# A change to a kernel

A Trainium2 kernel in raw Bass. Each change is traced through the code before it is run; then its result is given, and at the end why.

## The inputs

From the reference program:

~~~python
kernel_name = 'mk_flamingo_gated_d4_seqx_r8_0932b4'
~~~

The reference program's inputs, by name, type and shape:

~~~text
x: float32 [32, 56, 128]
ctx_1024: float32 [32, 1500, 128]
fside_1x16xSxS2_0: float32 [1, 16, 56, 1500]
mask_Bx1xSxS2_ik1: int32 [32, 1, 56, 1500]
mask_Bx1xSxS2_fk0: float32 [32, 1, 56, 1500]
g_xattn: float32 [4]
g_ffn: float32 [4]
L0_xattn_W_q: float32 [128, 128]
L0_xattn_b_q: float32 [128]
L0_xattn_W_k: float32 [128, 128]
L0_xattn_b_k: float32 [128]
L0_xattn_W_v: float32 [128, 128]
L0_xattn_b_v: float32 [128]
L0_xattn_W_o: float32 [128, 128]
L0_xattn_b_o: float32 [128]
L0_ffn_fast_b: float32 [16, 16]
L0_ffn_w_fc: float32 [512, 128]
L0_ffn_w_proj: float32 [128, 512]
L0_ffn_u: float32 [512, 16]
L0_ffn_v: float32 [16, 128]
L0_ffn_gate: float32 []
L1_xattn_w_q: float32 [128, 128]
L1_xattn_w_k: float32 [128, 128]
L1_xattn_w_v: float32 [128, 128]
L1_xattn_w_o: float32 [128, 128]
L1_ffn_gate_weight: float32 [8, 128]
L1_ffn_shared_gate_up: float32 [1876, 128]
L1_ffn_shared_down: float32 [128, 938]
L1_ffn_experts_gate_up: float32 [8, 1876, 128]
L1_ffn_experts_down: float32 [8, 128, 938]
L2_xattn_wq: float32 [128, 1024]
L2_xattn_wk: float32 [128, 1024]
L2_xattn_wv: float32 [128, 1024]
L2_xattn_wo: float32 [1024, 128]
L2_xattn_bo: float32 [128]
L2_xattn_w1: float32 [128, 512]
L2_xattn_b1: float32 [512]
L2_xattn_w2: float32 [512, 128]
L2_xattn_b2: float32 [128]
L2_xattn_ln1_g: float32 [128]
L2_xattn_ln1_b: float32 [128]
L2_xattn_ln2_g: float32 [128]
L2_xattn_ln2_b: float32 [128]
L2_ffn_router_w: float32 [8, 128]
L2_ffn_router_b: float32 [8]
L2_ffn_expert_weights: float32 [8, 128, 128]
L3_xattn_Wq: float32 [128, 128]
L3_xattn_bq: float32 [128]
L3_xattn_Wk: float32 [128, 128]
L3_xattn_bk: float32 [128]
L3_xattn_Wv: float32 [128, 128]
L3_xattn_bv: float32 [128]
L3_xattn_Wo: float32 [128, 128]
L3_xattn_bo: float32 [128]
L3_ffn_router_w: float32 [128, 8]
L3_ffn_router_b: float32 [8]
L3_ffn_expert_w: float32 [8, 128, 128]
L3_ffn_expert_b: float32 [8, 128]
~~~

## The kernel

This version passes the check below. Parts that the changes do not touch are left out, as marked.

~~~python
import itertools
import math
from contextlib import ExitStack
import numpy as np
import concourse.bass as bass
from concourse import mybir
F32 = mybir.dt.float32
I32 = mybir.dt.int32
BF16 = mybir.dt.bfloat16
ALU = mybir.AluOpType
ACT = mybir.ActivationFunctionType
AX = mybir.AxisListType
B, S, KEYS, D = 32, 56, 1500, 128
T = B * S
PAIR = 2 * S
TILES = T // PAIR
QUAD = 4 * PAIR
NQ = T // QUAD
H, DH = 16, 8
HP = H // 2
CH, KC = 12, 125
THIRD = KEYS // 3
BIG = 2.0 ** 100
LOW = -3.0e38
# ... lines 25 to 27 left out
E = 8
F1, F1C, F1K = 938, 118, 8
H2, DH2 = 16, 64
K_PART = (0, 0, 0, 1, 1, 2)
Q_PART = (0, 1, 2, 0, 1, 0)
PACKED = 16 * len(K_PART)
class Names:
    pass
def wait(eng, sem, count):
    if isinstance(count, int) and count <= 0:
        return
    eng.wait_ge(sem, count)
# ... lines 40 to 51 left out
        self.eng, self.sem, self.n = eng, sem, 0
# ... lines 53 to 57 left out
    ctx = ExitStack()
    r = Names()
    r.ctx = ctx
    r.sb = lambda n, shape, dt=F32: ctx.enter_context(nc.sbuf_tensor(f"{name}_{n}", shape, dt))
    r.ps = lambda n, shape: ctx.enter_context(nc.psum_tensor(f"{name}_{n}", shape, F32))
    sems = []
    def sem(n):
        sems.append(nc.alloc_semaphore(f"{name}_{n}"))
        return sems[-1]
# ... lines 67 to 69 left out
    r.sem = sem
# ... lines 71 to 78 left out
            def _(sp):
                sp.dma_start(g.x[:], a["x"].rearrange("(t p) d -> p t d", p=PAIR)).then_inc(loaded, 16)
                sp.dma_start(g.ident[:], a["c_ident"]).then_inc(loaded, 16)
                sp.dma_start(g.gates[:, 0:4], a["g_xattn"].partition_broadcast(PAIR)).then_inc(loaded, 16)
                sp.dma_start(g.gates[:, 4:8], a["g_ffn"].partition_broadcast(PAIR)).then_inc(loaded, 16)
                sp.wait_ge(loaded, 64)
            @block.scalar
            def _(act):
                act.wait_ge(loaded, 64)
                act.activation(g.gates[:], g.gates[:], ACT.Tanh).then_inc(tanhs, 1)
                act.wait_ge(tanhs, 1)
# ... lines 90 to 98 left out
        py = r.ps("py", [128, NQ, 512])
# ... lines 100 to 174 left out
            def _(sp):
                if out is not None:
                    if gate is not None:
                        sp.wait_ge(x_ready, NQ)
                    sp.dma_start(out.rearrange("(t p) d -> p t d", p=PAIR), g.x[:]).then_inc(stored, 16)
                    sp.wait_ge(stored, 16)
ACT_TAKES = (1, 4, 6)
DVE_TAKES = tuple(p for p in range(HP) if p not in ACT_TAKES)
HALF = KEYS // 2
QTR = KEYS // 4
V1 = 2 * DH + 1
VROW = HP * V1 + 32 - V1
def taken(by, n, p):
    return n * len(by) + sum(1 for i in by if i <= p)
def turned_attention(nc, g, name, a, w, mode):
    r = scope(nc, name)
    add = mode == "add"
    with r.ctx:
        wq, wk, wv = (r.sb(n, [D, D]) for n in ("wq", "wk", "wv"))
        wo = r.sb("wo", [D, 4, D])
        bq, bk, bo = (r.sb(n, [D, 1]) for n in ("bq", "bk", "bo"))
        bv = r.sb("bv", [128, D])
        tile_sum = r.sb("tile_sum", [128, 128])
        row_head = r.sb("row_head", [PACKED, 2])
        q_t, k_rest = g.y_t, g.xn_t[:, 0:KEYS]
        q_now = r.sb("q_now", [PACKED, 2, HP, S], BF16)
        q_blocks = r.sb("q_blocks", [PACKED, 2, HP, 2, S], BF16)
        k_parts = r.sb("k_parts", [D, 3, KEYS], BF16)
        k_packed = r.sb("k_packed", [PACKED, 2, HP, KEYS], BF16)
        ctx_t = r.sb("ctx_t", [D, 2, KEYS])
# ... lines 205 to 207 left out
        probs_t = r.sb("probs_t", [128, 2, CH, QUAD])
        q_parts = probs_t[:, 0, :, :].rearrange("p c q -> p (c q)").bitcast(BF16)[:, 0:3 * T].rearrange(
            "p (a t) -> p a t", a=3)
        tops = r.sb("tops", [PAIR, 2, HP, 2])
        neg_top = r.sb("neg_top", [PAIR, 2, HP])
        mixed, attn = (r.sb(n, [128, 2 * PAIR]) for n in ("mixed", "attn"))
        inv = r.sb("inv", [PAIR, HP])
        scores = [r.ps(f"scores{i}", [128, 2, 512]) for i in range(2)]
        pt = [r.ps(f"pt{i}", [128, 512]) for i in range(2)]
        po, side = r.ps("po", [128, 512]), r.ps("side", [128, 512])
# ... lines 218 to 228 left out
        q_in, ctx_in = (q_in_even, q_in_odd), (ctx_in_even, ctx_in_odd)
        k_in, mask_in = (k_in_even, k_in_odd), (mask_in_even, mask_in_odd)
        scale = 1.0 / math.sqrt(DH)
        NPART = len(K_PART)
        consts = [(wq, w["wq"]), (wk, w["wk"]), (wv, w["wv"]), (wo, w["wo_tiles"]), (row_head, a["c_row_head"]),
                  (tile_sum, a["c_tile_sum"])]
        if w["bq"] is not None:
            consts += [(bq, w["bq"]), (bk, w["bk"]), (bo, w["bo"]), (bv, w["bv"].partition_broadcast(128))]
        nconst = 16 * len(consts)
        def v_columns(n, b):
            return v[:, n % 3, 4 * b:4 * b + 4, 0:HP * V1].rearrange("p c (h e) -> p c h e", e=V1)[:, :, :, 1:V1]
        with nc.Block() as block:
# ... lines 241 to 244 left out
                def load_ctx(n):
                    wait(sp, v_turned, 3 * (n - 1))
                    sp.dma_start(ctx_t[:, n % 2, :], a["ctx_t"][n]).then_inc(ctx_in[n % 2], 16)
# ... lines 248 to 251 left out
                def load_queries(n):
                    wait(sp, blocks_ready, n - 1)
                    for i, part in enumerate(Q_PART):
                        rows = a["q_scratch"][part].rearrange("(p r) t -> r p t", r=16)[:, :, n * S:(n + 1) * S]
                        sp.dma_start(q_now[16 * i:16 * i + 16, n % 2, :, :], rows).then_inc(q_in[n % 2], 16)
# ... lines 257 to 359 left out
                def out(n):
                    pe.wait_ge(attn_ready, n + 1)
                    for i in range(4):
                        last = pe.matmul(side[:, 0:S], wo[:, i, :], attn[:, i * S:(i + 1) * S],
                                         start=(i == 0), stop=(i == 3))
                    last.then_inc(y_ready, 1)
# ... lines 366 to 412 left out
                def side_work(n, p):
                    if p < 6:
                        if n + 2 < B:
                            keys(n + 2, p) if p < 3 else values(n + 2, p - 3)
                    elif n > 0:
                        sums(n - 1) if p == 6 else widen(n - 1)
# ... lines 419 to 447 left out
            def _(act):
# ... lines 449 to 457 left out
                def keep(n, i):
                    act.wait_ge(k_turned, 3 * n + i + 1)
                    wait(act, k_stored, 16 * n)
                    act.activation(k_parts[:, 0, i * THIRD:(i + 1) * THIRD], side[:, 0:THIRD], ACT.Identity,
                                   bias=bk[:]).then_inc(high_ready, 1)
# ... lines 463 to 476 left out
                def mix(n):
                    act.wait_ge(pv_ready, 2 * n + 2)
                    wait(act, attn_ready, n)
                    act.activation(mixed[:], po[:, 0:2 * PAIR], ACT.Copy).then_inc(mixed_ready, 1)
                def finish(n):
                    act.wait_ge(y_ready, n + 1)
                    act.activation(g.y_t[:, n * S:(n + 1) * S], side[:, 0:S], ACT.Identity,
                                   bias=bo[:]).then_inc(y_copied, 1)
# ... lines 485 to 489 left out
                for n in range(B):
                    for p in range(HP):
                        before = (n, p - 2) if p > 1 else (n - 1, p + HP - 2)
# ... lines 493 to 516 left out
            def _(dve):
                def keep(n, i):
                    cols = slice(i * THIRD, (i + 1) * THIRD)
                    dve.wait_ge(high_ready, 3 * n + i + 1)
                    if n == 0:
                        dve.wait_ge(q_ready, NQ)
                    wait(dve, low_ready, 3 * (n - 1) + i + 1)
                    dve.scalar_tensor_tensor(k_rest[:, cols], side[:, 0:THIRD], bk[:], k_parts[:, 0, cols],
                                             ALU.add, ALU.subtract).then_inc(rest_ready, 1)
                def split_queries():
                    dve.wait_ge(q_ready, NQ)
                    dve.tensor_copy(q_parts[:, 0, :], q_t[:]).then_inc(q_split, 1)
                    dve.wait_ge(q_split, 1)
                    dve.tensor_tensor(q_t[:], q_t[:], q_parts[:, 0, :], ALU.subtract).then_inc(q_split, 1)
                    dve.wait_ge(q_split, 2)
                    dve.tensor_copy(q_parts[:, 1, :], q_t[:]).then_inc(q_split, 1)
                    dve.wait_ge(q_split, 3)
                    dve.tensor_tensor(q_parts[:, 2, :], q_t[:], q_parts[:, 1, :], ALU.subtract).then_inc(q_split, 1)
                def hold_values(n, b):
                    dve.wait_ge(v_turned, 3 * n + b + 1)
                    if b == 0:
                        wait(dve, pv_ready, 2 * (n - 2))
                    dve.tensor_tensor(v_columns(n, b),
                                      side[0:KC, :].rearrange("p (c h e) -> p c h e", c=4, e=2 * DH),
                                      bv[0:KC, :].rearrange("p (h e) -> p h e", e=2 * DH).unsqueeze(1).broadcast_to(
                                          (KC, 4, HP, 2 * DH)), ALU.add).then_inc(v_ready, 1)
                def shifted(n, p, h):
                    at = n * HP + p
                    dve.wait_ge(scores_ready, 2 * at + h + 1)
                    if h == 0:
                        wait(dve, pt_ready, 3 * (at - 2))
                        if add and p == 0:
                            dve.wait_ge(push_ready, 2 * n + 2)
                    cols = slice(h * HALF, (h + 1) * HALF)
                    dve.tensor_tensor_reduce(
                        out=logits[:, at % 3, cols].rearrange("p (b k) -> p b k", b=2), in0=scores[h][0:PAIR, :, 0:QTR],
                        in1=shift[:, n % 2 if add else 0, cols].rearrange("p (b k) -> p b k", b=2),
                        scale=1.0, scalar=LOW, op0=ALU.add, op1=ALU.max,
                        accum_out=tops[:, n % 2, p, h:h + 1]).then_inc(logits_ready, 1)
                def negate(n, p):
                    dve.wait_ge(logits_ready, 2 * (n * HP + p) + 2)
                    dve.tensor_scalar(neg_top[:, n % 2, p:p + 1], tops[:, n % 2, p, 0:1], tops[:, n % 2, p, 1:2], -1.0,
                                      ALU.max, ALU.mult).then_inc(neg_ready, 1)
                def lower(n, p):
                    dve.wait_ge(neg_ready, n * HP + p + 1)
                    at = logits[:, (n * HP + p) % 3, :]
                    dve.tensor_scalar(at, at, neg_top[:, n % 2, p:p + 1], None, ALU.add).then_inc(dve_lowered, 1)
                def invert(n):
                    dve.wait_ge(sums_ready, n + 1)
                    wait(dve, inv_wide, n)
                    dve.reciprocal(inv[:], side[0:PAIR, 0:HP]).then_inc(inv_ready, 1)
                def normalise(n):
                    dve.wait_ge(inv_wide, n + 1)
                    wait(dve, y_ready, n)
                    dve.tensor_tensor(attn[:], mixed[:], side[:, 0:2 * PAIR], ALU.mult).then_inc(attn_ready, 1)
                dve.wait_ge(ones_ready, 1)
                dve.wait_ge(const_in, nconst)
                for n in (0, 1):
                    for i in range(3):
                        keep(n, i)
                    for b in range(3):
                        hold_values(n, b)
                    if n == 0:
                        split_queries()
                for n in range(B):
                    for p in range(HP):
                        last = (n, p - 1) if p > 0 else (n - 1, HP - 1)
                        shifted(n, p, 0)
                        if 0 < p < 4 and n + 2 < B:
                            keep(n + 2, p - 1)
                        if last[0] >= 0 and last[1] in DVE_TAKES:
                            lower(*last)
                        shifted(n, p, 1)
                        if 3 <= p < 6 and n + 2 < B:
                            hold_values(n + 2, p - 3)
                        if p == 6 and n > 0:
                            invert(n - 1)
                        if p == 7 and n > 0:
                            normalise(n - 1)
# ... lines 596 to 601 stand in the diff
KEY_RING = 12
def masked_attention(nc, g, name, a, w):
    r = scope(nc, name)
    with r.ctx:
        wk, wv = (r.sb(n, [D, D]) for n in ("wk", "wv"))
        wo = r.sb("wo", [D, 4, D])
        bq, bk, bo = (r.sb(n, [D, 1]) for n in ("bq", "bk", "bo"))
        bv = r.sb("bv", [128, D])
        tile_sum = r.sb("tile_sum", [128, 128])
        row_head = r.sb("row_head", [PACKED, 2])
        pusher = r.sb("pusher", [PAIR, PAIR], BF16)
        bias = r.sb("bias", [PAIR, HP, KEYS])
        k_packed = r.sb("k_packed", [PACKED, KEY_RING, KEYS], BF16)
        ctx_t = r.sb("ctx_t", [D, KEYS])
        v = r.sb("v", [KC, 3, CH, VROW])
        logits = [r.sb(f"logits{i}", [PAIR, KEYS])[:] for i in range(2)]
        probs_t = r.sb("probs_t", [128, PV_RING, CH, PAIR])
        k_parts = r.sb("k_parts", [D, 2, 3, THIRD], BF16)
        masked = r.sb("masked", [PAIR, 2, KEYS], BF16)
        mask_in = r.sb("mask_in", [PAIR, THIRD], I32)
        out_t = r.sb("out_t", [KC, CH, S])
        q_blocks = r.sb("q_blocks", [PACKED, 2, HP, 2, S], BF16)
        good = r.sb("good", [128, 2, 512], I32)
        clean_late = r.sb("clean_late", [128, THIRD])
        mixed = r.sb("mixed", [128, 2 * PAIR])
        out_sum = r.sb("out_sum", [128, PAIR])
        tops = r.sb("tops", [PAIR, 2, HP, 2])
        neg_top = r.sb("neg_top", [PAIR, 2, HP])
# ... lines 630 to 634 left out
        q_now = x_rows[0:PACKED, KEYS:KEYS + HP * S].bitcast(BF16).rearrange("p (j a s) -> p j a s", j=2, a=HP)
        raw_k = g.xn_t[:, 0:2 * THIRD].rearrange("p (j k) -> p j k", j=2)
        clean_k = (g.xn_t[:, 2 * THIRD:3 * THIRD], clean_late[:])
        attn = g.xn_t[:, 3 * THIRD:3 * THIRD + 2 * PAIR]
# ... lines 639 to 641 left out
        wq = clean_late[:, 0:D]
        early = probs_t[:].rearrange("p a c q -> p (a c q)")
        q_parts = early[:, 0:3 * T // 2].bitcast(BF16).rearrange("p (a t) -> p a t", a=3)
        q_good = early[:, 3 * T // 2:5 * T // 2].bitcast(I32)
        q_below, q_t = early[:, 5 * T // 2:7 * T // 2], early[:, 7 * T // 2:9 * T // 2]
        q_raw = g.y_t
        scores = [r.ps(f"scores{i}", [128, 2, 512]) for i in range(2)]
        pt = [r.ps(f"pt{i}", [128, 512]) for i in range(2)]
        po, side = r.ps("po", [128, 512]), r.ps("side", [128, 512])
        (x_away, const_in, bias_in, ones_ready, clean_steps, q_turned, q_ready, q_guarded, q_split, q_stored, q_in_even,
# ... lines 652 to 656 left out
         y_copied, y_stored) = (
            r.sem(n) for n in (
# ... lines 659 to 666 left out
        q_in, k_stored = (q_in_even, q_in_odd), (k_stored_even, k_stored_odd)
        ctx_in, k_in = (ctx_in0, ctx_in1, ctx_in2), (k_in0, k_in1, k_in2)
        scale = 1.0 / math.sqrt(DH)
        NPART = len(K_PART)
        Q_CLEAN = 5
        consts = [(wk[:], w["wk"]), (wv[:], w["wv"]), (wo[:], w["wo_tiles"]), (row_head[:], a["c_row_head"]),
                  (tile_sum[:], a["c_tile_sum"]), (wq, w["wq"]), (bq[:], w["bq"]), (bk[:], w["bk"]), (bo[:], w["bo"]),
                  (bv[:], w["bv"].partition_broadcast(128))]
        nconst = 16 * len(consts)
        def third(i):
            return slice(i * THIRD, (i + 1) * THIRD)
        def v_columns(n, b):
            return v[:, n % 3, 4 * b:4 * b + 4, 0:HP * V1].rearrange("p c (h e) -> p c h e", e=V1)[:, :, :, 1:V1]
        def as_v(t):
            return t.rearrange("p (c h e) -> p c h e", c=4, e=2 * DH)
        with nc.Block() as block:
            @block.sync
            def _(sp):
                for dst, src in consts:
                    sp.dma_start(dst, src).then_inc(const_in, 16)
                sp.dma_start(a["x_scratch"], g.x[:]).then_inc(x_away, 16)
                def load_ctx(n, i):
                    wait(sp, v_turned, 3 * (n - 1) + i + 1)
                    sp.dma_start(ctx_t[:, third(i)], a["ctx_t"][n][:, third(i)]).then_inc(ctx_in[i], 16)
                def load_mask(n, i):
                    wait(sp, masked_ready, 3 * n + i)
                    for h in range(2):
                        sp.dma_start(mask_in[h * S:(h + 1) * S, :], w["mask"][n][:, third(i)]).then_inc(mask_loaded, 16)
# ... lines 695 to 697 left out
                def load_queries(n):
                    wait(sp, blocks_ready, n - 1)
                    for i, part in enumerate(Q_PART):
                        rows = a["q_scratch"][part].rearrange("(p r) t -> r p t", r=16)[:, :, n * S:(n + 1) * S]
                        sp.dma_start(q_now[16 * i:16 * i + 16, n % 2, :, :], rows).then_inc(q_in[n % 2], 16)
                def store_keys(n, i):
                    at = 3 * n + i
                    sp.wait_ge(low_ready, at + 1)
                    sp.dma_start(a["k_scratch"][n % 2].rearrange("a f k -> f a k")[:, :, third(i)],
                                 k_parts[:, at % 2, :, :]).then_inc(k_stored[at % 2], 16)
# ... lines 708 to 873 left out
                def sums(n):
                    pe.wait_ge(mixed_ready, n + 1)
                    pe.wait_ge(raw_v_ready, 3 * min(n + 4, B))
                    wait(pe, y_copied, n)
                    pe.matmul(side[:, 0:2 * PAIR], tile_sum[:], mixed[:], start=True, stop=True).then_inc(sums_ready, 1)
                def out(n):
                    pe.wait_ge(attn_ready, n + 1)
                    for i in range(4):
                        last = pe.matmul(side[:, 0:S], wo[:, i, :], attn[:, i * S:(i + 1) * S],
                                         start=(i == 0), stop=(i == 3))
                    last.then_inc(y_ready, 1)
# ... lines 885 to 1019 left out
                def mix(n):
                    act.wait_ge(pv_ready, 2 * n + 2)
                    act.wait_ge(out_ready, n + 1)
                    wait(act, attn_ready, n)
                    act.activation(mixed[:], po[:, 0:2 * PAIR], ACT.Copy)
                    act.activation(out_sum[:], po[:, 2 * PAIR:3 * PAIR], ACT.Copy).then_inc(po_read, 1)
                def finish(n):
                    act.wait_ge(y_ready, n + 1)
                    wait(act, y_stored, 16 * n)
                    act.activation(y_now, side[:, 0:S], ACT.Identity, bias=bo[:]).then_inc(y_copied, 1)
# ... lines 1030 to 1165 left out
                def negate(n, p):
                    dve.wait_ge(logits_ready, 2 * (n * HP + p) + 2)
                    dve.tensor_scalar(neg_top[:, n % 2, p:p + 1], tops[:, n % 2, p, 0:1], tops[:, n % 2, p, 1:2], -1.0,
                                      ALU.max, ALU.mult).then_inc(neg_ready, 1)
# ... lines 1170 to 1233 left out
def hidden_layer(nc, r, block, src, up, down, chunks, rows, act_fn, put, psum, extra=None):
    up_ready, raw_free, h_ready, down_ready, y_used = (
        r.sem(n) for n in ("up_ready", "raw_free", "h_ready", "down_ready", "y_used"))
    h = r.sb("h", [rows, 2, QUAD])
    pu = [psum("pu0", [128, 512]), psum("pu1", [128, 512])]
    py = [psum("py0", [128, 512]), psum("py1", [128, 512])]
# ... lines 1240 to 1270 left out
    def _(dve):
        if extra is not None:
            extra["vector"](dve)
        for q in range(NQ):
            dve.wait_ge(down_ready, (q + 1) * chunks)
            put(dve, q, py[q % 2][:, 0:QUAD]).then_inc(y_used, 1)
def ternary(dve, chain, w, r, name, rows, cols):
    scale, half, neg = (r.sb(f"{name}_{n}", [128, rows]) for n in ("scale", "half", "neg"))
# ... lines 1279 to 1300 left out
        loaded, steps, w_ready, w_turned, w_copied, low_ready, low_copied, mid_ready, mid_copied = (
            r.sem(n) for n in ("loaded", "steps", "w_ready", "w_turned", "w_copied", "low_ready",
                               "low_copied", "mid_ready", "mid_copied"))
# ... lines 1304 to 1360 left out
            def _(sp):
                for dst, src in loads:
                    sp.dma_start(dst, src).then_inc(loaded, 16)
# ... lines 1364 to 1368 left out
def mixture(nc, g, name, a, w_router, b_router, weigh, w_experts, gate, b_experts=None):
# ... lines 1370 to 1381 left out
        py = [r.ps(f"py{i}", [128, 2, 512]) for i in range(3)]
# ... lines 1383 to 1387 left out
        values = lambda t: py[t % 3][0:PAIR, :, :].rearrange("p a (e d) -> p (a e) d", d=D)
# ... lines 1389 to 1520 left out
        steps_at, before = r.sb("steps_at", [PAIR, STEPS1]), r.sb("before", [PAIR, E, E])
        blocks_at = r.sb("blocks_at", [1, NB])
        earlier, ones = r.sb("earlier", [PAIR, PAIR]), r.sb("ones", [PAIR, PAIR])
# ... lines 1524 to 1526 left out
        sums = [r.sb(f"sums{i}", [PAIR, 2 * TILES, E]) for i in range(2)]
# ... lines 1528 to 1532 left out
        loaded, logits_ready, steps, arg_ready, exp_ready, hot_ready, rank_ready, zeros_ready = (
            r.sem(n) for n in ("loaded", "logits_ready", "steps", "arg_ready", "exp_ready", "hot_ready",
                               "rank_ready", "zeros_ready"))
# ... lines 1536 to 1554 left out
            def _(pool):
                pool.memset(o.zeros[:], 0.0).then_inc(zeros_ready, 1)
# ... lines 1557 to 1570 left out
            def _(act):
                act.wait_ge(arg_ready, 1)
                act.activation(p[:], p[:], ACT.Exp).then_inc(exp_ready, 1)
# ... lines 1574 to 1645 left out
        pg, pu, py = ([r.ps(f"{n}{i}", [128, 512]) for i in range(2)] for n in ("pg", "pu", "py"))
        pt = r.ps("pt", [128, 512])
        scattered, turned, rows_ready, up_ready, silu_ready, h_ready, down_ready, taken, summed = (
            r.sem(n) for n in ("scattered", "turned", "rows_ready", "up_ready", "silu_ready", "h_ready",
                               "down_ready", "taken", "summed"))
# ... lines 1651 to 1702 left out
                def turn(c):
                    pe.wait_ge(block_in[c % 3], 16 * (c // 3 + 1))
                    wait(pe, rows_ready, c)
                    for i in range(size(c)):
                        last = pe.transpose(pt[:, i * BLK:(i + 1) * BLK], rows_in[:, c % 3, i, :], g.ident[:])
                    last.then_inc(turned, 1)
# ... lines 1709 to 1817 left out
def attention2(nc, g, a):
    whole = scope(nc, "attn2")
    INNER, HW = H2 * DH2, 512
    with whole.ctx:
        q_t = whole.sb("q_t", [128, HP, T])
        w_vo = whole.sb("w_vo", [D, H2, D])
        wk = whole.sb("wk", [D, INNER])
        bo = whole.sb("bo", [D, 1])
        r = scope(nc, "attn2q")
        with r.ctx:
            wq, wv_t, wo = r.sb("wq", [D, INNER]), r.sb("wv_t", [DH2, H2, D]), r.sb("wo", [DH2, H2, D])
# ... lines 1829 to 1838 left out
                def _(sp):
                    for dst, src in ((wq[:], a["wq2"]), (wk[:], a["wk2"]), (wv_t[:], a["wv2_t"].rearrange("(h r) c -> r h c", r=DH2)),
                                     (wo[:], a["wo2"].rearrange("(h r) c -> r h c", r=DH2)), (bo[:], a["bo2"])):
                        sp.dma_start(dst, src).then_inc(loaded, 16)
                    sp.wait_ge(loaded, 80)
# ... lines 1844 to 1915 left out
            ctx = r.sb("ctx", [KC, 2, CH, D])
# ... lines 1917 to 1925 left out
            q_now = r.sb("q_now", [128, HP, S])
            pk = [r.ps(f"pk{i}", [128, 2, 512]) for i in range(2)]
            pg = r.ps("pg", [128, 2, 512])
            pt, pz = r.ps("pt", [128, 512]), r.ps("pz", [128, 512])
# ... lines 1930 to 2136 left out
    with r.ctx:
# ... lines 2138 to 2141 left out
        with nc.Block() as block:
            @block.sync
            def _(sp):
                for dst, src in ((g2[:], a["ln2_g"]), (s2[:], a["ln2_b"]), (w1[:], a["w1_2"].rearrange("i (k f) -> i k f", k=4)),
                                 (w2[:], a["w2_2"].rearrange("(k f) o -> f k o", f=128)), (b1[:], a["b1_2"]), (b2[:], a["b2_2"])):
                    sp.dma_start(dst, src).then_inc(loaded, 16)
                sp.wait_ge(loaded, 96)
            @block.vector
            def _(dve):
                dve.tensor_tensor(g.y_t[:], g.y_t[:], g.xn_t[:], ALU.add).then_inc(added, 1)
                dve.wait_ge(added, 1)
# ... lines 2153 to 2155 left out
        def put(dve, q, y):
            cols = g.y_t[:, q * QUAD:(q + 1) * QUAD]
# ... lines 2158 to 2160 left out
def constants():
    rows, f = np.arange(PAIR), np.arange(D)
# ... lines 2163 to 2174 left out
        "c_tile_sum": ((f // 32 * 32)[None, :] == f[:, None]).astype(np.float32),
# ... lines 2176 to 2179 left out
    for grp, i, j in itertools.product(range(2), range(2), range(4)):
        at, row = 32 * j + 1 + DH * i, (4 * grp + j) * 2 * DH + DH * i
# ... lines 2182 to 2191 left out
def layout(i):
# ... lines 2193 to 2215 left out
    out.update(w_fc=f("L0_ffn_w_fc"), w_proj=f("L0_ffn_w_proj"), v_t=c(i["L0_ffn_v"].T),
# ... lines 2217 to 2225 left out
               wq2=f("L2_xattn_wq"), wk2=f("L2_xattn_wk"), wv2_t=c(i["L2_xattn_wv"].T), wo2=f("L2_xattn_wo"),
               bo2=col("L2_xattn_bo"), w1_2=f("L2_xattn_w1"), w2_2=f("L2_xattn_w2"),
               b1_2=c(i["L2_xattn_b1"].reshape(4, 128).T), b2_2=col("L2_xattn_b2"),
               ln1_g=col("L2_xattn_ln1_g"), ln1_b=col("L2_xattn_ln1_b"), ln1_g_row=f("L2_xattn_ln1_g"),
               ln1_b_row=f("L2_xattn_ln1_b"), ln2_g=col("L2_xattn_ln2_g"), ln2_b=col("L2_xattn_ln2_b"))
    out.update(constants())
    return out
def loads(nc, name, pairs):
    r = scope(nc, name)
    with r.ctx:
        loaded = r.sem("loaded")
        with nc.Block() as block:
            @block.sync
            def _(sp):
                for dst, src in pairs:
                    sp.dma_start(dst[:], src).then_inc(loaded, 16)
                sp.wait_ge(loaded, 16 * len(pairs))
def program(nc, a, only=None):
    with ExitStack() as ctx:
        g = Names()
        sb = lambda n, shape: ctx.enter_context(nc.sbuf_tensor(n, shape, F32))
        g.x, g.ident, g.gates = sb("x_sb", [PAIR, TILES, D]), sb("ident", [128, 128]), sb("gates", [PAIR, 8])
        g.xn_t, g.y_t = sb("xn_t", [D, T]), sb("y_t", [D, T])
        a = dict(a)
        a["q_scratch"] = nc.dram_tensor("q_scratch", (3, D, T), BF16, kind="Internal").ap()
        a["y_scratch"] = nc.dram_tensor("y_scratch", (D, T), F32, kind="Internal").ap()
        a["x_scratch"] = nc.dram_tensor("x_scratch", (PAIR, TILES, D), F32, kind="Internal").ap()
        a["k_scratch"] = nc.dram_tensor("k_scratch", (2, 3, D, KEYS), BF16, kind="Internal").ap()
        parts = [
            lambda: masked_attention(nc, g, "attn0", a, dict(
# ... lines 2256 to 2263 stand in the diff
            lambda: turned_attention(nc, g, "attn3", a, dict(
                wq=a["wq3"], wk=a["wk3"], wv=a["wv3"], wo_tiles=a["wo3_tiles"], bq=a["bq3"], bk=a["bk3"], bv=a["bv3"], bo=a["bo3"],
                mask=a["mask3"]), "add"),
            lambda: mixture(nc, g, "ffn3", a, a["router3"], a["router3_b"], "top1", a["experts3"], 7, a["experts3_b"]),
        ]
        setup(nc, g, a)
        gate = None
        for n, part in enumerate(parts):
            if only is not None and n != only:
                continue
            if n == 4:
                with ExitStack() as own:
                    g.z_t = own.enter_context(nc.sbuf_tensor("z_t", [D, T], F32))
                    twice = [own.enter_context(nc.sbuf_tensor(m, [D, 1], F32)) for m in ("ln1_gain", "ln1_shift")]
                    loads(nc, "ln1", ((twice[0], a["ln1_g"]), (twice[1], a["ln1_b"])))
                    norm(nc, g, f"norm{n}", gate=gate, twice=(twice[0][:], twice[1][:]))
                    part()
            elif n == 3:
                with ExitStack() as own:
                    g.rows = own.enter_context(nc.sbuf_tensor("rows", [PAIR, TILES, D], F32))
                    norm(nc, g, f"norm{n}", gate=gate, rows=g.rows)
                    part()
            else:
                norm(nc, g, f"norm{n}", gate=gate)
                part()
            gate = n // 2 + 4 * (n % 2) if n not in (3, 5, 7) else None
# ... lines 2290 to 2302 left out
~~~

## The check

Each version is built for the chip and then run in the instruction-level simulator with its race detector on. The run must end, and the outputs must be finite and agree with the reference within bounds. A version can fail by a data race, a semaphore race, a deadlock, NaN or inf, wrong values, a read of memory that it has not written, or a refusal by the build. The simulator fills memory that was never written with NaN and refuses most reads of bytes that still belong to an earlier tile.

## Change 1, to the kernel above

~~~diff
--- before.py
+++ after.py
@@ -596,6 +596,408 @@
                         negate(n, p)
                 if HP - 1 in DVE_TAKES:
                     lower(B - 1, HP - 1)
+                invert(B - 1)
+                normalise(B - 1)
+def direct_attention(nc, g, name, a, w):
+    r = scope(nc, name)
+    FULL = PACKED + 3
+    with r.ctx:
+        wq, wk, wv = (r.sb(n, [D, D]) for n in ("wq", "wk", "wv"))
+        wo = r.sb("wo", [D, 4, D])
+        bq, bk, bo = (r.sb(n, [D, 1]) for n in ("bq", "bk", "bo"))
+        bv = r.sb("bv", [128, D])
+        tile_sum = r.sb("tile_sum", [128, 128])
+        row_head = r.sb("row_head", [PACKED, 2])
+        q_t, k_rest = g.y_t, g.xn_t[:, 0:KEYS]
+        q_now = r.sb("q_now", [PACKED, 2, HP, S], BF16)
+        q_blocks = r.sb("q_blocks", [FULL, 2, HP, 2, S], BF16)
+        k_parts = r.sb("k_parts", [D, 3, KEYS], BF16)
+        k_packed = r.sb("k_packed", [FULL, 2, HP, KEYS], BF16)
+        ctx_t = r.sb("ctx_t", [D, 2, KEYS])
+        v = r.sb("v", [KC, 3, CH, VROW])
+        ident16 = r.sb("ident16", [PAIR, PAIR], BF16)
+        probs_t = r.sb("probs_t", [128, 2, CH, QUAD])
+        q_parts = probs_t[:, 0, :, :].rearrange("p c q -> p (c q)").bitcast(BF16)[:, 0:3 * T].rearrange(
+            "p (a t) -> p a t", a=3)
+        tops = r.sb("tops", [PAIR, 2, HP, 2])
+        neg_top = r.sb("neg_top", [PAIR, 2, HP])
+        neg_rest = r.sb("neg_rest", [PAIR, 2])
+        neg_parts = r.sb("neg_parts", [PAIR, 2, HP, 3], BF16)
+        mixed, attn = (r.sb(n, [128, 2 * PAIR]) for n in ("mixed", "attn"))
+        inv = r.sb("inv", [PAIR, HP])
+        scores = [r.ps(f"scores{i}", [128, 2, 512]) for i in range(2)]
+        pt = [r.ps(f"pt{i}", [128, 512]) for i in range(2)]
+        po, side = r.ps("po", [128, 512]), r.ps("side", [128, 512])
+        (const_in, ones_ready, packed_ones, bias_ready, q_turned, q_ready, q_split, q_stored, q_in_even, q_in_odd, blocks_ready,
+         ctx_in_even, ctx_in_odd, k_turned, high_ready, rest_ready, mid_ready, low_ready, k_stored, k_in_even, k_in_odd,
+         v_turned, v_ready, scores_ready, tops_ready, neg_ready, neg_split, rows_turned, rows_ready,
+         pt_ready, exp_ready, pv_ready, mixed_ready, sums_ready, inv_ready, inv_wide, attn_ready, y_ready, y_copied) = (
+            r.sem(n) for n in (
+                "const_in", "ones_ready", "packed_ones", "bias_ready", "q_turned", "q_ready", "q_split", "q_stored", "q_in_even",
+                "q_in_odd", "blocks_ready", "ctx_in_even", "ctx_in_odd", "k_turned", "high_ready", "rest_ready",
+                "mid_ready", "low_ready", "k_stored", "k_in_even", "k_in_odd", "v_turned", "v_ready",
+                "scores_ready", "tops_ready", "neg_ready", "neg_split", "rows_turned", "rows_ready", "pt_ready",
+                "exp_ready", "pv_ready", "mixed_ready", "sums_ready", "inv_ready", "inv_wide", "attn_ready", "y_ready",
+                "y_copied"))
+        q_in, ctx_in = (q_in_even, q_in_odd), (ctx_in_even, ctx_in_odd)
+        k_in = (k_in_even, k_in_odd)
+        scale = 1.0 / math.sqrt(DH)
+        NPART = len(K_PART)
+        consts = [(wq, w["wq"]), (wk, w["wk"]), (wv, w["wv"]), (wo, w["wo_tiles"]), (row_head, a["c_row_head"]),
+                  (tile_sum, a["c_tile_sum"])]
+        if w["bq"] is not None:
+            consts += [(bq, w["bq"]), (bk, w["bk"]), (bo, w["bo"]), (bv, w["bv"].partition_broadcast(128))]
+        nconst = 16 * len(consts)
+        def v_columns(n, b):
+            return v[:, n % 3, 4 * b:4 * b + 4, 0:HP * V1].rearrange("p c (h e) -> p c h e", e=V1)[:, :, :, 1:V1]
+        with nc.Block() as block:
+            @block.sync
+            def _(sp):
+                for dst, src in consts:
+                    sp.dma_start(dst[:], src).then_inc(const_in, 16)
+                def load_ctx(n):
+                    wait(sp, v_turned, 3 * (n - 1))
+                    sp.dma_start(ctx_t[:, n % 2, :], a["ctx_t"][n]).then_inc(ctx_in[n % 2], 16)
+                def load_queries(n):
+                    wait(sp, blocks_ready, n - 1)
+                    for i, part in enumerate(Q_PART):
+                        rows = a["q_scratch"][part].rearrange("(p r) t -> r p t", r=16)[:, :, n * S:(n + 1) * S]
+                        sp.dma_start(q_now[16 * i:16 * i + 16, n % 2, :, :], rows).then_inc(q_in[n % 2], 16)
+                def pack_keys(n):
+                    scratch = a["k_scratch"][n % 2]
+                    sp.wait_ge(low_ready, 3 * (n + 1))
+                    sp.dma_start(scratch.rearrange("a f k -> f a k"), k_parts[:]).then_inc(k_stored, 16)
+                    sp.wait_ge(k_stored, 16 * (n + 1))
+                    wait(sp, pt_ready, (n - 1) * 3 * HP)
+                    for i, part in enumerate(K_PART):
+                        if n > 1:
+                            sp.wait_ge(scores_ready, 2 * ((n - 1) * HP + i))
+                        sp.dma_start(k_packed[16 * i:16 * i + 16, n % 2, :, :],
+                                     scratch[part].rearrange("(p r) k -> r p k", r=16)).then_inc(k_in[n % 2], 16)
+                load_ctx(0)
+                load_ctx(1)
+                pack_keys(0)
+                sp.wait_ge(q_split, 4)
+                sp.dma_start(a["q_scratch"].rearrange("a f t -> f a t"), q_parts).then_inc(q_stored, 16)
+                sp.wait_ge(q_stored, 16)
+                load_queries(0)
+                load_queries(1)
+                pack_keys(1)
+                load_ctx(2)
+                for n in range(B):
+                    if n + 3 < B:
+                        load_ctx(n + 3)
+                    if n + 2 < B:
+                        load_queries(n + 2)
+                        pack_keys(n + 2)
+            @block.gpsimd
+            def _(pool):
+                if w["bq"] is None:
+                    for t in (bq, bk, bo, bv):
+                        pool.memset(t[:], 0.0)
+                pool.tensor_copy(ident16[:], g.ident[0:PAIR, 0:PAIR])
+                pool.memset(v[:], 1.0).then_inc(ones_ready, 1)
+                pool.wait_ge(ones_ready, 1)
+                pool.wait_ge(const_in, nconst)
+                pool.tensor_scalar(bq[:], bq[:], scale, None, ALU.mult).then_inc(bias_ready, 1)
+                def blocks(n):
+                    pool.wait_ge(q_in[n % 2], (n // 2 + 1) * NPART * 16)
+                    wait(pool, pt_ready, (n - 1) * 3 * HP)
+                    pool.tensor_tensor(q_blocks[0:PACKED, n % 2, :, :, :],
+                                       q_now[:, n % 2, :, :].unsqueeze(2).broadcast_to((PACKED, HP, 2, S)),
+                                       row_head[:].unsqueeze(1).unsqueeze(3).broadcast_to((PACKED, HP, 2, S)),
+                                       ALU.mult).then_inc(blocks_ready, 1)
+                def split(n, i):
+                    cols = slice(i * THIRD, (i + 1) * THIRD)
+                    pool.wait_ge(rest_ready, 3 * n + i + 1)
+                    wait(pool, k_stored, 16 * n)
+                    pool.tensor_copy(k_parts[:, 1, cols], k_rest[:, cols]).then_inc(mid_ready, 1)
+                    pool.wait_ge(mid_ready, 3 * n + i + 1)
+                    pool.tensor_tensor(k_parts[:, 2, cols], k_rest[:, cols], k_parts[:, 1, cols],
+                                       ALU.subtract).then_inc(low_ready, 1)
+                def part(n, p):
+                    at = n * HP + p
+                    neg, rest = neg_top[:, n % 2, p:p + 1], neg_rest[:, at % 2:at % 2 + 1]
+                    to = neg_parts[:, n % 2, p, :]
+                    pool.wait_ge(neg_ready, at + 1)
+                    pool.tensor_copy(to[:, 0:1], neg).then_inc(neg_split, 1)
+                    pool.wait_ge(neg_split, 4 * at + 1)
+                    pool.tensor_tensor(rest, neg, to[:, 0:1], ALU.subtract).then_inc(neg_split, 1)
+                    pool.wait_ge(neg_split, 4 * at + 2)
+                    pool.tensor_copy(to[:, 1:2], rest).then_inc(neg_split, 1)
+                    pool.wait_ge(neg_split, 4 * at + 3)
+                    pool.tensor_tensor(to[:, 2:3], rest, to[:, 1:2], ALU.subtract).then_inc(neg_split, 1)
+                for i in range(3):
+                    split(0, i)
+                blocks(0)
+                for i in range(3):
+                    split(1, i)
+                for n in range(B):
+                    for p in range(HP):
+                        if 1 <= p < 4 and n + 2 < B:
+                            split(n + 2, p - 1)
+                        if p == 4 and n + 1 < B:
+                            blocks(n + 1)
+                        part(n, p)
+            @block.tensor
+            def _(pe):
+                pe.wait_ge(const_in, nconst)
+                for q in range(NQ):
+                    pe.matmul(scores[q // 2][:, q % 2, 0:QUAD], wq[:], g.xn_t[:, q * QUAD:(q + 1) * QUAD],
+                              start=True, stop=True).then_inc(q_turned, 1)
+                def keys(n, i):
+                    if i == 0:
+                        pe.wait_ge(ctx_in[n % 2], (n // 2 + 1) * 16)
+                        wait(pe, v_ready, 3 * n)
+                        wait(pe, y_copied, n - 3)
+                    wait(pe, rest_ready, 3 * n + i)
+                    pe.matmul(side[:, 0:THIRD], wk[:], ctx_t[:, n % 2, i * THIRD:(i + 1) * THIRD],
+                              start=True, stop=True).then_inc(k_turned, 1)
+                def values(n, b):
+                    pe.wait_ge(rest_ready, 3 * n + 3)
+                    wait(pe, v_ready, 3 * n + b)
+                    for c in range(4 * b, 4 * b + 4):
+                        last = pe.matmul(side[0:KC, (c % 4) * D:(c % 4 + 1) * D],
+                                         ctx_t[:, n % 2, c * KC:(c + 1) * KC], wv[:], start=True, stop=True)
+                    last.then_inc(v_turned, 1)
+                def sums(n):
+                    pe.wait_ge(mixed_ready, n + 1)
+                    pe.wait_ge(v_ready, 3 * min(n + 4, B))
+                    wait(pe, y_copied, n - 1)
+                    for grp in range(2):
+                        last = pe.matmul(side[0:PAIR, 4 * grp:4 * grp + 4], mixed[:, grp * PAIR:(grp + 1) * PAIR],
+                                         tile_sum[:, 0:128:32], start=True, stop=True)
+                    last.then_inc(sums_ready, 1)
+                def widen(n):
+                    pe.wait_ge(inv_ready, n + 1)
+                    for p in range(HP):
+                        last = pe.matmul(side[32 * (p % 4):32 * (p % 4) + 32, (p // 4) * PAIR:(p // 4 + 1) * PAIR],
+                                         inv[:, p:p + 1].broadcast_to((PAIR, 32)), g.ident[0:PAIR, 0:PAIR],
+                                         start=True, stop=True)
+                    last.then_inc(inv_wide, 1)
+                def out(n):
+                    pe.wait_ge(attn_ready, n + 1)
+                    for i in range(4):
+                        last = pe.matmul(side[:, 0:S], wo[:, i, :], attn[:, i * S:(i + 1) * S],
+                                         start=(i == 0), stop=(i == 3))
+                    last.then_inc(y_ready, 1)
+                def score(n, p, h):
+                    at = 2 * (n * HP + p) + h
+                    if p == 0 and h == 0:
+                        pe.wait_ge(blocks_ready, n + 1)
+                        pe.wait_ge(k_in[n % 2], (n // 2 + 1) * NPART * 16)
+                    wait(pe, tops_ready, at - 1)
+                    if h == 0:
+                        wait(pe, rows_ready, n * HP + p - 1)
+                    for b in range(2):
+                        last = pe.matmul(scores[h][0:PAIR, b, 0:QTR],
+                                         q_blocks[0:PACKED, n % 2, p, :, :].rearrange("p a s -> p (a s)"),
+                                         k_packed[0:PACKED, n % 2, p, h * HALF + b * QTR:h * HALF + (b + 1) * QTR],
+                                         start=True, stop=True)
+                    last.then_inc(scores_ready, 1)
+                def rows(n, p):
+                    at = n * HP + p
+                    pe.wait_ge(neg_split, 4 * at + 4)
+                    pe.wait_ge(tops_ready, min(2 * at + 3, 2 * HP * B))
+                    pe.matmul(scores[0][PACKED:FULL, 0, 384:384 + PAIR], neg_parts[:, n % 2, p, :], ident16[:],
+                              start=True, stop=True).then_inc(rows_turned, 1)
+                def turn(n, p, t):
+                    at = n * HP + p
+                    if t == 0:
+                        pe.wait_ge(rows_ready, at + 1)
+                    wait(pe, exp_ready, 3 * at + t - 1)
+                    for c in range(4 * t, 4 * t + 4):
+                        last = pe.matmul(pt[(3 * at + t) % 2][0:KC, (c % 4) * PAIR:(c % 4 + 1) * PAIR],
+                                         k_packed[:, n % 2, p, c * KC:(c + 1) * KC],
+                                         q_blocks[:, n % 2, p, :, :].rearrange("p a s -> p (a s)"),
+                                         start=True, stop=True)
+                    last.then_inc(pt_ready, 1)
+                def weigh(n, grp, chunks):
+                    if chunks[0] == 0:
+                        pe.wait_ge(exp_ready, 3 * (n * HP + 4 * grp + 4))
+                        pe.wait_ge(v_ready, 3 * (n + 1))
+                        if grp == 0:
+                            wait(pe, mixed_ready, n)
+                    for c in chunks:
+                        for j in range(4):
+                            p = 4 * grp + j
+                            last = pe.matmul(po[32 * j:32 * j + 32, grp * PAIR:(grp + 1) * PAIR],
+                                             v[:, n % 3, c, V1 * p:V1 * p + 32],
+                                             probs_t[0:KC, grp, c, j * PAIR:(j + 1) * PAIR],
+                                             start=(c == 0), stop=(c == CH - 1))
+                    if chunks[-1] == CH - 1:
+                        last.then_inc(pv_ready, 1)
+                pe.wait_ge(q_ready, NQ)
+                pe.wait_ge(ones_ready, 1)
+                pe.wait_ge(packed_ones, 1)
+                for n in (0, 1):
+                    for i in range(3):
+                        keys(n, i)
+                    for i in range(3):
+                        values(n, i)
+                FIRST, SECOND = range(0, CH // 2), range(CH // 2, CH)
+                def side_work(n, p):
+                    if p < 6:
+                        if n + 2 < B:
+                            keys(n + 2, p) if p < 3 else values(n + 2, p - 3)
+                    elif n > 0:
+                        sums(n - 1) if p == 6 else widen(n - 1)
+                for n in range(B):
+                    for p in range(HP):
+                        before = (n, p - 2) if p > 1 else (n - 1, p + HP - 2)
+                        some = before[0] >= 0
+                        score(n, p, 0)
+                        if some:
+                            turn(*before, 0)
+                        if p == 0 and n > 1:
+                            out(n - 2)
+                        score(n, p, 1)
+                        if some:
+                            turn(*before, 1)
+                        side_work(n, p)
+                        if n + p > 0:
+                            rows(*(n, p - 1) if p > 0 else (n - 1, HP - 1))
+                        if some:
+                            turn(*before, 2)
+                        if p in (6, 7):
+                            weigh(n, 0, FIRST if p == 6 else SECOND)
+                        if p in (2, 3) and n > 0:
+                            weigh(n - 1, 1, FIRST if p == 2 else SECOND)
+                rows(B - 1, HP - 1)
+                for p in (HP - 2, HP - 1):
+                    for t in range(3):
+                        turn(B - 1, p, t)
+                weigh(B - 1, 1, FIRST)
+                weigh(B - 1, 1, SECOND)
+                out(B - 2)
+                sums(B - 1)
+                widen(B - 1)
+                out(B - 1)
+            @block.scalar
+            def _(act):
+                act.wait_ge(bias_ready, 1)
+                for q in range(NQ):
+                    act.wait_ge(q_turned, q + 1)
+                    act.activation(q_t[:, q * QUAD:(q + 1) * QUAD], scores[q // 2][:, q % 2, 0:QUAD], ACT.Identity,
+                                   bias=bq[:], scale=scale).then_inc(q_ready, 1)
+                def keep(n, i):
+                    act.wait_ge(k_turned, 3 * n + i + 1)
+                    wait(act, k_stored, 16 * n)
+                    act.activation(k_parts[:, 0, i * THIRD:(i + 1) * THIRD], side[:, 0:THIRD], ACT.Identity,
+                                   bias=bk[:]).then_inc(high_ready, 1)
+                def place(n, p):
+                    act.wait_ge(rows_turned, n * HP + p + 1)
+                    act.activation(q_blocks[PACKED:FULL, n % 2, p, :, :].rearrange("p a s -> p (a s)"),
+                                   scores[0][PACKED:FULL, 0, 384:384 + PAIR], ACT.Copy).then_inc(rows_ready, 1)
+                def exp(n, p, t):
+                    at = n * HP + p
+                    if at == 0 and t == 0:
+                        act.wait_ge(q_stored, 16)
+                    if p % 4 == 0 and t == 0:
+                        wait(act, pv_ready, 2 * (n - 1) + p // 4 + 1)
+                    act.wait_ge(pt_ready, 3 * at + t + 1)
+                    act.activation(probs_t[0:KC, p // 4, 4 * t:4 * t + 4, (p % 4) * PAIR:(p % 4 + 1) * PAIR],
+                                   pt[(3 * at + t) % 2][0:KC, 0:QUAD].rearrange("p (c q) -> p c q", c=4),
+                                   ACT.Exp).then_inc(exp_ready, 1)
+                def mix(n):
+                    act.wait_ge(pv_ready, 2 * n + 2)
+                    wait(act, attn_ready, n)
+                    act.activation(mixed[:], po[:, 0:2 * PAIR], ACT.Copy).then_inc(mixed_ready, 1)
+                def finish(n):
+                    act.wait_ge(y_ready, n + 1)
+                    act.activation(g.y_t[:, n * S:(n + 1) * S], side[:, 0:S], ACT.Identity,
+                                   bias=bo[:]).then_inc(y_copied, 1)
+                for n in (0, 1):
+                    for i in range(3):
+                        keep(n, i)
+                for n in range(B):
+                    for p in range(HP):
+                        before = (n, p - 2) if p > 1 else (n - 1, p + HP - 2)
+                        last = (n, p - 1) if p > 0 else (n - 1, HP - 1)
+                        for t in range(3):
+                            if t == 2 and last[0] >= 0:
+                                place(*last)
+                            if before[0] >= 0:
+                                exp(*before, t)
+                            if p == 0 and t == 0 and n > 1:
+                                finish(n - 2)
+                            if t == 1 and p < 3 and n + 2 < B:
+                                keep(n + 2, p)
+                        if p == 4 and n > 0:
+                            mix(n - 1)
+                place(B - 1, HP - 1)
+                for p in (HP - 2, HP - 1):
+                    for t in range(3):
+                        exp(B - 1, p, t)
+                finish(B - 2)
+                mix(B - 1)
+                finish(B - 1)
+            @block.vector
+            def _(dve):
+                def keep(n, i):
+                    cols = slice(i * THIRD, (i + 1) * THIRD)
+                    dve.wait_ge(high_ready, 3 * n + i + 1)
+                    if n == 0:
+                        dve.wait_ge(q_ready, NQ)
+                    wait(dve, low_ready, 3 * (n - 1) + i + 1)
+                    dve.scalar_tensor_tensor(k_rest[:, cols], side[:, 0:THIRD], bk[:], k_parts[:, 0, cols],
+                                             ALU.add, ALU.subtract).then_inc(rest_ready, 1)
+                def split_queries():
+                    dve.wait_ge(q_ready, NQ)
+                    dve.tensor_copy(q_parts[:, 0, :], q_t[:]).then_inc(q_split, 1)
+                    dve.wait_ge(q_split, 1)
+                    dve.tensor_tensor(q_t[:], q_t[:], q_parts[:, 0, :], ALU.subtract).then_inc(q_split, 1)
+                    dve.wait_ge(q_split, 2)
+                    dve.tensor_copy(q_parts[:, 1, :], q_t[:]).then_inc(q_split, 1)
+                    dve.wait_ge(q_split, 3)
+                    dve.tensor_tensor(q_parts[:, 2, :], q_t[:], q_parts[:, 1, :], ALU.subtract).then_inc(q_split, 1)
+                def hold_values(n, b):
+                    dve.wait_ge(v_turned, 3 * n + b + 1)
+                    if b == 0:
+                        wait(dve, pv_ready, 2 * (n - 2))
+                    dve.tensor_tensor(v_columns(n, b),
+                                      side[0:KC, :].rearrange("p (c h e) -> p c h e", c=4, e=2 * DH),
+                                      bv[0:KC, :].rearrange("p (h e) -> p h e", e=2 * DH).unsqueeze(1).broadcast_to(
+                                          (KC, 4, HP, 2 * DH)), ALU.add).then_inc(v_ready, 1)
+                def top(n, p, h):
+                    dve.wait_ge(scores_ready, 2 * (n * HP + p) + h + 1)
+                    dve.tensor_reduce(tops[:, n % 2, p, h:h + 1], scores[h][0:PAIR, :, 0:QTR], AX.XY,
+                                      ALU.max).then_inc(tops_ready, 1)
+                def negate(n, p):
+                    dve.wait_ge(tops_ready, 2 * (n * HP + p) + 2)
+                    dve.tensor_scalar(neg_top[:, n % 2, p:p + 1], tops[:, n % 2, p, 0:1], tops[:, n % 2, p, 1:2], -1.0,
+                                      ALU.max, ALU.mult).then_inc(neg_ready, 1)
+                def invert(n):
+                    dve.wait_ge(sums_ready, n + 1)
+                    wait(dve, inv_wide, n)
+                    dve.reciprocal(inv[:], side[0:PAIR, 0:HP]).then_inc(inv_ready, 1)
+                def normalise(n):
+                    dve.wait_ge(inv_wide, n + 1)
+                    wait(dve, y_ready, n)
+                    dve.tensor_tensor(attn[:], mixed[:], side[:, 0:2 * PAIR], ALU.mult).then_inc(attn_ready, 1)
+                dve.memset(k_packed[PACKED:FULL, :, :, :].rearrange("r j p k -> r (j p k)"), 1.0).then_inc(packed_ones, 1)
+                dve.wait_ge(ones_ready, 1)
+                dve.wait_ge(const_in, nconst)
+                for n in (0, 1):
+                    for i in range(3):
+                        keep(n, i)
+                    for b in range(3):
+                        hold_values(n, b)
+                    if n == 0:
+                        split_queries()
+                for n in range(B):
+                    for p in range(HP):
+                        top(n, p, 0)
+                        if 0 < p < 4 and n + 2 < B:
+                            keep(n + 2, p - 1)
+                        top(n, p, 1)
+                        if 3 <= p < 6 and n + 2 < B:
+                            hold_values(n + 2, p - 3)
+                        if p == 6 and n > 0:
+                            invert(n - 1)
+                        if p == 7 and n > 0:
+                            normalise(n - 1)
+                        negate(n, p)
                 invert(B - 1)
                 normalise(B - 1)
 PV_RING = 6
@@ -2256,8 +2658,8 @@
                 wq=a["wq0"], wk=a["wk0"], wv=a["wv0"], wo_tiles=a["wo0_tiles"], bq=a["bq0"], bk=a["bk0"], bv=a["bv0"],
                 bo=a["bo0"], mask=a["mask0"], mask_t=a["mask0_t"])),
             lambda: ffn0(nc, g, a),
-            lambda: turned_attention(nc, g, "attn1", a, dict(
-                wq=a["wq1"], wk=a["wk1"], wv=a["wv1"], wo_tiles=a["wo1_tiles"], bq=None), "plain"),
+            lambda: direct_attention(nc, g, "attn1", a, dict(
+                wq=a["wq1"], wk=a["wk1"], wv=a["wv1"], wo_tiles=a["wo1_tiles"], bq=None)),
             lambda: ffn1(nc, g, a),
             lambda: attention2(nc, g, a),
             lambda: mixture(nc, g, "ffn2", a, a["router2"], a["router2_b"], "top2", a["experts2"], 6),
~~~

### Trace

1. The diff, hunk by hunk.
 - Hunk 1 adds `direct_attention`. New SBUF: `q_blocks` and `k_packed` on FULL = 99 partitions, `ident16`, `neg_rest`, `neg_parts`. PSUM: `scores` 4 banks, `pt` 2, `po`, `side`. New semaphores include `packed_ones`, `tops_ready`, `neg_split`, `rows_turned`, `rows_ready`. The trailing `invert`/`normalise` lines of the turned kernel reappear unchanged.
 - Hunk 2 switches part "attn1" from `turned_attention(..., "plain")` to `direct_attention`, with `bq=None`.

2. Space and shapes. T = 1792, QUAD = 448, NQ = 4. PSUM is 4+2+1+1 = 8 banks. SBUF bytes per partition: k_packed 48000, probs_t 43008, v 3·12·151·4 = 21744, ctx_t 12000, k_parts 9000, q_blocks 3584, q_now 1792, weights about 3.6 KB, globals about 23 KB, small ones a few KB. That is near 170 KB, well below 208 KiB.

3. Arithmetic. `rows` computes neg_partsᵀ·I, with K=112 and M=3, into `scores[0][96:99, 0, 384:496]`. It stays inside a bank, and partition 96 is a legal column tile. `place` copies it to `q_blocks[96:99, n%2, p]`, same start partition 96. The values are already bf16 parts, so the cast loses nothing. `k_packed[96:99]` is 1.0, so `turn` with K=99 gives k·q − max in [125,112] pieces, 448 columns in one bank. The column order (a s) equals the partition order of `scores` and `neg_top`. The maths holds.

4. Who writes every new operand before its read? `ident16` is written by a Pool copy without an increment, followed by `memset(v).then_inc(ones_ready)`. The Trainium skill's GPSIMD text says each core serves its own partitions in order and an instruction completes when all eight cores are done, so the memset's completion implies the copy on every core. PE has `wait_ge(ones_ready, 1)`. `k_packed[96:99]` is set by the DVE memset, and PE waits `packed_ones`. The key DMAs touch 0:96 only. The zeroed biases precede the same memset, and ACT waits `bias_ready`.

5. Can `rows` collide with `top` in bank 0, quadrant 3? `rows(at)` waits `tops_ready >= 2*at+3`, which is top(at+1, 0). For at=0 that is 3: two tops of item 0 and one of item 1. On PE, score(1,0) precedes rows(0), and the next writer of `scores[0]` is score(2,0). The last trip, at=255, gives min(513, 512) = 512, all tops. DVE is out of those banks; top(at+1,1) reads `scores[1]`.

6. Can score(at+2, 0) collide with `place(at)`? It has `wait(pe, rows_ready, at+1)`, since n·HP+p−1 = at+1, so ACT has finished reading item at. For item 2 the count is 1, place(0). The tops wait there is `at - 1` = 3, top(1,0). Both readers are closed.

7. Reuse of the small buffers. `neg_parts[n%2,p]` is rewritten 16 items later; `part(at)` waits `neg_ready`, which follows top(at), which follows score(at), which PE issues after rows(at−2). Matmuls complete in program order, so the old read is done. `neg_top` follows the same chain, as `rows` had waited `neg_split 4*at+4`. `neg_rest` is Pool only, with identical partitions on each core, and every dependent step has a wait. `place` overwriting `q_blocks[96:99]` follows a `rows_turned` issued after turn(n−2,p).

8. Keys and queries. `pack_keys(m)` waits `pt_ready (m-1)*24`, all turns of m−2, hence all its scores too. `blocks(m)` uses the same count. The k_scratch slot of m−2 has been read: keys(m,0) on PE comes after score(m−2,0,0), which waited the full `k_in` of 96·(count). `load_queries(m)` waits `blocks_ready m-1`. `load_ctx(m)` waits values of m−2. No two generations of one DMA semaphore are in flight around a wait.

9. Does the startup hang? PE: projection, q_ready, keys(0), values(0). DVE: keep(0), hold(0), split_queries, which lets SP store the queries and load q_now. Pool blocks(0) waits for that, then split(1) follows; DVE keep(1,0) needs only `low_ready` 1. SP reached k_stored 16 in pack_keys(0). pack_keys(1) gets `low_ready` 6. It proceeds.

10. A middle trip for cycles, block n.
 - Step (n,3): PE runs score, turn, values(n+2,0), rows(n,2), turn, weigh(n−1,1). values waits `rest_ready 3m+3`, given by DVE keep after top(n,3,0). rows(n,2) needs negate(n,2), the end of DVE step 2, and top(n,3,0). hold_values(n+2,0) waits `pv_ready` 2n, from the weigh ending that same PE step; no PE line before it needs that hold.
 - Step (n,6): DVE `invert` precedes negate(n,6); sums(n−1) precedes rows(n,5), whose negate is one step earlier. sums needs mix(n−1), from ACT step 4, and hold of DVE step 5.
 - Step (n,7): widen needs inv_ready, and rows(n,6) needs negate(n,6); both are from step 6 of DVE.
 - ACT places (at−1) before exp(at−2,2), matching rows(at−1) before turn(at−2,2).
 - Pool blocks(n+1) at p=4 needs turn(n−1,7,2), at PE step (n,1), which needs only earlier parts.
 No cycle appears.

11. `side` in the last blocks. With no keys at n=30 and 31, sums(n−1) waits only `y_copied` n−2, short of finish(n−2). Is its read exposed? sums also waits `mixed_ready` n, and mix(n−1) follows finish(n−2) on ACT, a strict FIFO by the Trainium skill. The tail has finish(B−2), then mix(B−1). Ordered.

12. probs_t and po. exp(n,0,0) waits pv_ready 2n−1, exp(n,4,0) waits 2n; weigh(n,0) waits `mixed_ready` n. The alias `q_parts` is guarded by `q_stored`. Group 1's start flags follow group 0's finished sums. In weigh, the four j lie in four quadrants, so interleaved accumulation keeps its bits.

13. Legality. Pool operands are all SBUF; bf16 meets bf16 in each new matmul. `top` reduces a PSUM [112,2,375] over XY into fp32 [112,1]; the builder's shape rule for this is not printed. `scope`'s exit lines are left out too.

14. Weighing: no fault has been followed to a failure. The riskiest new access is the `rows` matmul sharing bank 0 of `scores[0]` with `top` and `place`; `pe.wait_ge(tops_ready, min(2 * at + 3, ...))` and the `rows_ready` wait in `score` close it. The forecast is a pass, with small doubt over builder checks on the reduce.

Verdict before the run: it passes the check (chance of passing: 87 in 100).

### Result

The version failed with a data race.

~~~text
PsumBankConflict: PSUM bank conflict (core 0): PE WRITE(attn1_scores0) and the earlier Activation READ(attn1_scores0) both use PSUM bank 0, partitions 96-127, and nothing orders them: the earlier instruction is Activation instruction #2775 and engine PE is only synchronized with Activation instructions through #2773.
Prior Instruction I-45190 : ACT Activation wait:S[attn1_rows_turned]>=255 out=[dt.bfloat16@attn1_q_blocks_set+173600:[[1792, 3], [1, 112]]] in=[dt.float32@attn1_scores0_set+98688:[[1024, 3], [1, 112]], 0, 1, 0] func=ActivationFunctionType.Copy  update:S[attn1_rows_ready]++1
Current Instruction I-42541 :  PE Matmult wait:S[attn1_tops_ready]>=512 out=[dt.float32@attn1_scores0_set+98688:[[1024, 3], [1, 112]]] in=[dt.bfloat16@attn1_ident16_set:[[112, 112], [1, 112]], dt.bfloat16@attn1_neg_parts_set+45:[[48, 112], [1, 3]]] start_tensor_calc=True stop_tensor_calc=True tile_size=(128, 32) tile_position=(0, 96)  update:S[attn1_rows_turned]++1
~~~

## Trying a fix

The message sets the PE matmul of `rows(B - 1, HP - 1)`, item 255 (`tops_ready` >= 512), against the earlier ACT read of `place` for item 254 (`rows_turned` >= 255). Both use `scores[0][PACKED:FULL, 0, 384:384 + PAIR]`. For every other item, `rows(at)` stands behind score(at+1, 0), whose `rows_ready` wait asks for `at`, so place(at-1) is done. Item 255 has no following score: PE has asked for 254 only, places 0 to 253. Its exp wait in turn(253, 2) asks for 760, which is exp(253, 0), two ACT instructions before place(254), matching #2773 and #2775. The added tail call `rows(B - 1, HP - 1)` sets it off; step 6 considers only score. The repair must order rows after the previous place. A wait inside `rows` covers all items, the tail included.

~~~diff
--- before.py
+++ after.py
@@ -799,4 +799,5 @@
                     at = n * HP + p
                     pe.wait_ge(neg_split, 4 * at + 4)
+                    wait(pe, rows_ready, at)
                     pe.wait_ge(tops_ready, min(2 * at + 3, 2 * HP * B))
                     pe.matmul(scores[0][PACKED:FULL, 0, 384:384 + PAIR], neg_parts[:, n % 2, p, :], ident16[:],
~~~

The wait asks for 255 at the last item, so place(254) has read the bank. Elsewhere score already asked for the same count. It adds no cycle: place(254) needs rows(254) and the exps before it need turns issued earlier. Increment 256 comes only after rows(255), hence after the wait. The remaining tail is ordered by its own waits, `mixed_ready`, `inv_ready`, `inv_wide` and `attn_ready` among them. The remaining doubt is a hidden fault in the tail or a later numerical disagreement. Chance of passing: 91 in 100.

The patched version passed the check.

The run confirms that ordering the last `rows` behind the previous `place` removes the reported race, and that no further fault shows in the check; the patched version was not run on a chip. The patch cures the fault. In the loop the wait repeats a count that `score` has already required, so no part of the change is given up.

## Why change 1 failed

The rule is in the Trainium skill's PSUM page: two engines that touch one bank and quadrant must be ordered by a semaphore. Before `rows(at)` overwrites the slot, PE must know that `place(at-1)` has read it.

`rows` waited only on `neg_split` and `tops_ready`, which concern Pool and DVE, so in the loop its protection came from the neighbouring `score`.

That page reports a collision error and wrong data on trn2, so a run on a chip can end in that error or with wrong data when the accesses overlap. Even without overlap, item 254's rows can be overwritten before ACT reads them.

The trace in hindsight. The forecast before the change was run was wrong. Step 5 is true as far as it goes but stopped short: its last trip, "min(513, 512) = 512, all tops", tested `rows` against `top`. Step 6 tested `place` against the next `score`. The third pair, `rows(at)` against `place(at-1)`, was never visited, although both use one fixed slot.

Step 14 then took the `rows_ready` wait in `score` to close the bank. That assumed that such a score precedes every `rows`, and the call peeled out behind the loop has none. The `turn` calls that wait for more come after it.

The counts of step 6 for `score` are right, but they do not cover the tail.

To carry over. Where a reused buffer is protected by a wait in a neighbouring call, check each call peeled out of the loop: compare the count needed for the previous reader with the highest count that the writing engine has actually waited for.
